# A change to a kernel

A Trainium2 kernel in raw Bass. Each change is traced through the code before it is run; then its result is given, and at the end why.

## The inputs

From the reference program:

~~~python
kernel_name = 'mk_flamingo_gated_d2_seqx_r8_5703f4'
~~~

The reference program's inputs, by name, type and shape:

~~~text
x: float32 [2, 512, 128]
ctx_768: float32 [2, 154, 96]
mask_BxS2_bk0: bool [2, 154]
g_xattn: float32 [2]
g_ffn: float32 [2]
L0_xattn_ln_x_g: float32 [96]
L0_xattn_ln_x_b: float32 [96]
L0_xattn_ln_l_g: float32 [128]
L0_xattn_ln_l_b: float32 [128]
L0_xattn_qn_g: float32 [64]
L0_xattn_kn_g: float32 [64]
L0_xattn_Wq: float32 [128, 128]
L0_xattn_Wkv: float32 [256, 96]
L0_xattn_Wlkv: float32 [256, 128]
L0_xattn_Wo: float32 [128, 128]
L0_xattn_bo: float32 [128]
L0_ffn_Wr: float32 [128, 8]
L0_ffn_Wg: float32 [8, 128, 512]
L0_ffn_Wu: float32 [8, 128, 512]
L0_ffn_Wd: float32 [8, 512, 128]
L1_xattn_wq: float32 [128, 128]
L1_xattn_bq: float32 [128]
L1_xattn_wk: float32 [96, 128]
L1_xattn_bk: float32 [128]
L1_xattn_wv: float32 [96, 128]
L1_xattn_bv: float32 [128]
L1_xattn_wo: float32 [128, 128]
L1_xattn_bo: float32 [128]
L1_ffn_Ws1: float32 [128, 512]
L1_ffn_bs1: float32 [512]
L1_ffn_Ws2: float32 [256, 128]
L1_ffn_bs2: float32 [128]
L1_ffn_We1: float32 [12, 128, 768]
L1_ffn_be1: float32 [12, 768]
L1_ffn_We2: float32 [12, 384, 128]
L1_ffn_be2: float32 [12, 128]
L1_ffn_Wr: float32 [128, 12]
L1_ffn_br: float32 [12]
~~~

## The kernel

This version passes the check below. Parts that the changes do not touch are left out, as marked.

~~~python
from contextlib import ExitStack
import concourse.bass as bass
from concourse import mybir
from concourse.alu_op_type import AluOpType as ALU
ACT = mybir.ActivationFunctionType
AX = mybir.AxisListType
F32 = mybir.dt.float32
F32R = mybir.dt.float32r
U8 = mybir.dt.uint8
I32 = mybir.dt.int32
P = 128
B, S, D = 2, 512, 128
T = B * S // P
TB = S // P
N = B * S
# ... lines 16 to 20 left out
E0, E1 = 8, 12
# ... lines 22 to 28 left out
COLS = 512
class Layer:
    def __init__(self, experts, blocks, function, shared_blocks):
        self.experts, self.blocks, self.function = experts, blocks, function
        self.shared_blocks = shared_blocks
        self.pairs = experts // 2
        self.steps = 4 * blocks
        self.all_experts = experts + (1 if shared_blocks else 0)
    def place(self, s, last):
        if last and s >= self.steps and self.shared_blocks:
            r = s - self.steps
            return 4 + r // self.shared_blocks, r % self.shared_blocks, self.shared_blocks
        return s // self.blocks, s % self.blocks, self.blocks
    def last_steps(self):
        return self.steps + 2 * self.shared_blocks
def flamingo(nc, A, out):
    with ExitStack() as ctx:
# ... lines 46 to 49 left out
        xres = sb("xres", [P, T, D])
        z = sb("z", [P, T, D])
        zT = sb("zT", [P, N])
        ident = sb("ident", [P, P])
        sel = sb("sel", [P, 13, P], F32R)
# ... lines 55 to 57 left out
        half = sb("half", [P, 32])
        stats = sb("stats", [P, T, 6])
        mv = sb("mv", [P, T, 2])
        rstd = sb("rstd", [P, T])
# ... lines 62 to 69 left out
        tg = sb("tg", [P, 4])
# ... lines 71 to 76 left out
        br = sb("br", [P, E1])
        wr0 = sb("wr0", [P, E0])
        wr1 = sb("wr1", [P, E1])
# ... lines 80 to 85 left out
        woT = sb("woT", [P, P])
        w1 = sb("w1", [P, 2, P])
# ... lines 88 to 90 left out
        be2 = sb("be2", [P, P])
# ... lines 92 to 94 left out
        mcol = sb("mcol", [P, 4])
        pad1 = sb("pad1", [P, 1])
        qkv = sb("qkv", [P, T, 3 * P])
# ... lines 98 to 111 left out
        small = sb("small", [P, 16, T * 12])
        comb_st = sb("comb_st", [P, T, P])
        combT = sb("combT", [P, N], F32R)
        comb_w = sb("comb_w", [P, T, 13])
        biases = sb("biases", [P, 2, 6])
        selp = sb("selp", [P, 2, P], F32R)
        selpk = sb("selpk", [P, P], F32R)
        raw = sb("raw", [P, 2, 1536])
# ... lines 120 to 133 stand in the diff
        const_ready, zeroed = sem("const_ready"), sem("zeroed")
        var_ready, rstd_ready, z_ready, zT_psum, zT_ready = (
            sem(n) for n in ("var_ready", "rstd_ready", "z_ready", "zT_psum", "zT_ready"))
# ... lines 137 to 144 left out
        mx_psum, mx_used, zh_ready, zl_ready = (sem(n) for n in ("mx_psum", "mx_used", "zh_ready", "zl_ready"))
# ... lines 146 to 149 left out
        beT_psum, beT_ready, yinit_psum, y_init = (sem(n) for n in ("beT_psum", "beT_ready", "yinit_psum", "y_init"))
        shift_staged, shift_psum, shift_ready = sem("shift_staged"), sem("shift_psum"), sem("shift_ready")
        scores_ready, probs_ready, pv_done = sem("scores_ready"), sem("probs_ready"), sem("pv_done")
        oT_ready, o_psum, res_ready = sem("oT_ready"), sem("o_psum"), sem("res_ready")
        route_psum, gap_ready, e_ready, comb_staged, comb_psum, comb_ready = (
            sem(n) for n in ("route_psum", "gap_ready", "e_ready", "comb_staged", "comb_psum", "comb_ready"))
        y_turned, y_added, out_done = sem("y_turned"), sem("y_added"), sem("out_done")
        ffn_sem = [{n: sem(f"{n}_{i}") for n in (
# ... lines 158 to 160 left out
        LAYERS = [Layer(E0, 4, ACT.Silu, 0), Layer(E1, 3, ACT.Gelu, 2)]
        def bcast(ap, *shape):
            return ap.broadcast_to(list(shape))
        def linked(eng, link):
            count = [0]
            def do(ins, wait=True):
                count[0] += 1
                ins.then_inc(link, 1)
                if wait:
                    eng.wait_ge(link, count[0])
# ... lines 171 to 174 left out
        q_s0 = q_s[:, 0:2048].rearrange("p (h n) -> p h n", h=H0)
        k_a0 = k_a[:, :].rearrange("p (s b h k) -> p s b h k", s=2, b=B, h=H0)
        k_b0 = k_b[:, :].rearrange("p (s b h k) -> p s b h k", s=2, b=B, h=H0)
        v_a0 = v_a[:, 0:2560].rearrange("p (t h c) -> p t h c", h=H0, c=P)
        v_b0 = v_b[:, 0:512].rearrange("p (b h c) -> p b h c", b=B, h=H0)
# ... lines 180 to 182 left out
        k_a1 = k_a[:, 0:4096].rearrange("p (b g j k) -> p b g j k", b=B, g=G1, j=4)
# ... lines 184 to 189 stand in the diff
            x_rows = A["x"].rearrange("b (t p) d -> p (b t) d", p=P)
            sp.dma_start(xres[:, :, :], x_rows).then_inc(x_in, 16)
# ... lines 192 to 194 left out
            for dst, src in (
# ... lines 196 to 199 left out
                sp.dma_start(dst, src).then_inc(w0_in, 16)
            for dst, src in (
# ... lines 202 to 211 left out
                sp.dma_start(dst, src).then_inc(vec_in, 16)
            sp.wait_ge(const_ready, 1)
            for b in range(B):
                sp.dma_start(mcol8[:, b:b + 1], A["mask_BxS2_bk0"][b, 0:P].unsqueeze(1)).then_inc(vec_in, 16)
                for j in range(H0):
                    sp.dma_start(mcol8[64 * j:64 * j + KR, 2 + b:3 + b],
                                 A["mask_BxS2_bk0"][b, P:CK].unsqueeze(1)).then_inc(vec_in, 16)
# ... lines 219 to 311 left out
        def _(pool):
# ... lines 313 to 325 left out
            def power(count, dst, exponents, x=None):
                pool.wait_ge(var_ready, count)
                pool.tensor_tensor(dst, dst if x is None else x, exponents, ALU.pow).then_inc(rstd_ready, 1)
# ... lines 329 to 355 left out
            def ffn(layer, between):
# ... lines 357 to 382 left out
                if layer == 1:
                    pool.wait_ge(beT_ready, 1)
                    pool.wait_ge(ffn_sem[0]["down_done"], LAYERS[0].pairs * LAYERS[0].steps + 2)
# ... lines 386 to 389 left out
                with pool.Fori(0, L.pairs - 1) as k:
                    for b in range(2):
                        used = L.steps * k + (b + 1) * 2 * L.blocks
                        pool.wait_ge(q["hid_ready"], used + 1)
# ... lines 394 to 399 left out
                for b in range(2):
                    used = L.steps * k + (b + 1) * 2 * L.blocks
                    if b == 0 and L.shared_blocks:
                        pool.wait_ge(q["hid_ready"], used + 1)
# ... lines 404 to 409 left out
                if L.shared_blocks:
# ... lines 411 to 417 stand in the diff
                pool.memset(v_a[:, :], 0.0).then_inc(zeroed, 1)
# ... lines 419 to 447 stand in the diff
                    act.wait_ge(q["hid_ready"], g + 2)
                    act.wait_ge(q["down_done"], g + 1)
                    copy(hh[:, s % 2, :], ps[:, 2 + s % 4, :]).then_inc(q["hh_ready"], 1)
                    if j == 0:
                        m, n = 4 * k + u, u % 2
# ... lines 453 to 489 stand in the diff
            copy(wcat[:, :], ps[:, 2, 0:3 * P])
            copy(wkvT[:, :], ps[0:DC, 3, 0:2 * P])
            copy(woT[:, :], ps[:, 3, 2 * P:3 * P]).then_inc(wT_ready, 1)
# ... lines 493 to 506 left out
            for m in range(2):
                act.wait_ge(zT_psum, m + 1)
                act.activation(zT[:, m * COLS:(m + 1) * COLS], ps[:, m, :], ACT.Identity,
                               scale=colv[:, 0:1], bias=colv[:, 1:2]).then_inc(zT_ready, 1)
# ... lines 511 to 514 left out
            for t in range(T):
                act.wait_ge(proj_psum, t + 1)
                copy(qkv[:, t, :], ps[:, t % 4, 0:3 * P]).then_inc(proj_used, 1)
# ... lines 518 to 530 left out
            for i in range(0, 16, 2):
                act.wait_ge(turn_psum, i + 1)
                copy(turned_to0(i), turned_bank0(i)).then_inc(turned_a, 1)
            for m in range(2):
                act.wait_ge(shift_psum, m + 1)
# ... lines 536 to 552 stand in the diff
            for t in range(T + 1):
# ... lines 554 to 556 left out
                if t >= 2:
                    act.wait_ge(q1_full_psum, t - 1)
# ... lines 559 to 594 stand in the diff
                    pe.wait_ge(q["y_used"], m + 1)
                    pe.matmul(ps[:, 6 + n, :], selp[:, b, :], combT[:, n * COLS:(n + 1) * COLS],
                              start=True, stop=True).then_inc(q["c_ready"], 1)
                def down(k, s, last):
                    u, j, blocks = L.place(s, last)
# ... lines 600 to 604 left out
                    pe.wait_ge(q["hl_ready"], g + 3)
                    w = slice((2 * blocks + j) * P, (2 * blocks + j + 1) * P)
                    bank = ps[:, 6 + n, :]
                    pe.matmul(bank, wl[:, b, w], hh[:, s % 2, :], start=(j == 0), stop=False)
                    pe.matmul(bank, wh[:, b, w], hl[:, s % 2, :], start=False, stop=False)
                    pe.matmul(bank, wh[:, b, w], hh[:, s % 2, :], start=False, stop=(j == blocks - 1))\
# ... lines 611 to 636 stand in the diff
                    scores(u, ps[:, u % 4, :]).then_inc(scores_ready, 1)
# ... lines 638 to 670 stand in the diff
                pe.wait_ge(q["y_summed"], units + 2)
                for t in range(T):
                    last = turn(ps[:, t // 4, t % 4 * P:(t % 4 + 1) * P], yT[:, t * P:(t + 1) * P])
# ... lines 674 to 682 left out
            turn(ps[:, 3, 2 * P:3 * P], wo0[:, :]).then_inc(wT_psum, 1)
            pe.wait_ge(ctx_in, 32)
            pe.wait_ge(cz_ready, 4)
            for bank, src in ((4, ctx_z), (5, ctx_rows)):
                for b in range(B):
# ... lines 688 to 694 stand in the diff
                last = pe.matmul(ps[:, 6 + m // 2, m % 2 * 256:m % 2 * 256 + 256], cT[:, m, :], wkvT[:, :],
                                 start=True, stop=True)
            last.then_inc(cproj_psum, 1)
            pe.wait_ge(zT_ready, 2)
# ... lines 699 to 705 left out
            for i in range(16):
                pe.wait_ge(staged, 2 if i < 4 else 3)
                if i >= 8:
                    done = turned_v if i % 2 else turned_a
                    pe.wait_ge(done, (i - 8) // 2 + 1)
# ... lines 711 to 728 left out
            for t in range(T):
                last = turn(ps[:, t // 4, t % 4 * P:(t % 4 + 1) * P], comb_st[:, t, :])
                if t % 4 == 3:
# ... lines 732 to 764 stand in the diff
            turn_result(0)
            pe.wait_ge(w1_in, N_W1)
            turn(ps[:, 7, 0:P], beR[:, :]).then_inc(beT_psum, 1)
# ... lines 768 to 772 left out
            for i in range(4):
                if i == 1:
                    pe.wait_ge(beT_ready, 1)
                for g in range(G1):
# ... lines 777 to 783 stand in the diff
                                 w1[:, 0, :], start=True, stop=True)
# ... lines 785 to 787 left out
            def turn_queries(t, bank, done):
# ... lines 789 to 791 left out
                last.then_inc(done, 1)
# ... lines 793 to 809 left out
            def scores1(u, bank):
# ... lines 811 to 814 left out
            def values1(u, p):
# ... lines 816 to 821 left out
                    v = v_a1[:, b, a, (4 * c + j) * P:(4 * c + j + 1) * P]
# ... lines 823 to 836 stand in the diff
            turn_result(1)
        @block.vector
        def _(dve):
            do = linked(dve, dve_link)
            def statistics(x, st, out_mv, parts):
                for i, (rows, m) in enumerate(parts):
# ... lines 843 to 855 stand in the diff
                dve.wait_ge(gate_ready, 1)
                dve.wait_ge(z_ready, T * (index + 1))
# ... lines 858 to 883 stand in the diff
                def row(i):
                    return small[:, i, 0:T]
                def over(i, n=experts):
# ... lines 887 to 898 stand in the diff
                    do(dve.tensor_tensor(v(3), v(source), over(13 + i), ALU.is_equal))
                    do(dve.tensor_tensor(v(3), v(3), first, ALU.mult))
# ... lines 901 to 904 left out
                dve.tensor_tensor(row(15), row(14), row(13), ALU.subtract).then_inc(gap_ready, 1)
# ... lines 906 to 913 left out
                cols = LAYERS[layer].all_experts
                w = comb_w[:, :, 0:cols]
                do(dve.tensor_tensor(comb_w[:, :, 0:experts], v(9), v(10), ALU.add))
                if cols > experts:
                    do(dve.tensor_copy(comb_w[:, :, experts:cols], tg[:, 3:4].unsqueeze(1).broadcast_to([P, T, 1])))
                do(dve.tensor_copy(comb_st[:, :, 0:cols].bitcast(F32R), w))
                dve.tensor_tensor(comb_st[:, :, LO:LO + cols].bitcast(F32R), w, comb_st[:, :, 0:cols], ALU.subtract)\
# ... lines 921 to 939 stand in the diff
                    dve.wait_ge(q["hh_ready"], g + 1)
                    dve.wait_ge(q["down_done"], g + 1)
                    dve.tensor_tensor(hl[:, s % 2, :], ps[:, 2 + s % 4, :], hh[:, s % 2, :].bitcast(F32),
                                      ALU.subtract).then_inc(q["hl_ready"], 1)
                def weigh(k, u, end):
                    m, n = 4 * k + u, u % 2
                    dve.wait_ge(q["down_done"], L.steps * k + end + 2)
# ... lines 947 to 965 stand in the diff
                    if j == blocks - 1:
                        weigh(k, u, s)
            def add_result(layer):
                for m in range(2):
                    dve.wait_ge(y_turned, 2 * layer + m + 1)
                    part = xres[:, 4 * m:4 * m + 4, :].rearrange("p t d -> p (t d)")
                    dve.tensor_tensor(part, part, ps[:, m, :], ALU.add).then_inc(y_added, 1)
# ... lines 973 to 977 left out
            dve.tensor_scalar(crstd[0:KR, 2:4], cmv[0:KR, 2:4, 1:2].rearrange("p a o -> p (a o)"), LN_EPS, None,
                              ALU.add).then_inc(var_ready, 1)
            dve.wait_ge(rstd_ready, 1)
            for m in range(4):
                rows = slice(0, P if m < 2 else KR)
# ... lines 983 to 989 stand in the diff
            do(dve.tensor_scalar(mcol[:, :], mcol8[:, :], BIG, -BIG, ALU.mult, ALU.add))
            do(dve.tensor_tensor(gqk[:, :], gq[:, :], gk[:, :], ALU.mult))
            do(dve.tensor_scalar(gqk[:, :], gqk[:, :], HD0 ** -0.5, None, ALU.mult))
# ... lines 993 to 997 left out
            dve.tensor_scalar(css[:, :, :], css[:, :, :], 1.0 / HD0, RMS_EPS2, ALU.mult, ALU.max).then_inc(var_ready, 1)
            dve.wait_ge(rstd_ready, 3)
            do(dve.tensor_tensor(ckeys, ckeys, crn[:, :, :].unsqueeze(3).broadcast_to([P, 4, H0, HD0]), ALU.mult))
            dve.wait_ge(zeroed, 5)
            for rows, blocks, heads in ((slice(0, P), slice(0, 2), slice(0, 2)),
                                        (slice(0, 64), slice(2, 4), slice(0, 1)), (slice(64, P), slice(2, 4), slice(1, 2))):
                src = ckeys[rows, blocks, heads, :]
# ... lines 1005 to 1015 left out
            dve.tensor_scalar(ss[:, :, :], ss[:, :, :], 1.0 / HD0, RMS_EPS2, ALU.mult, ALU.max).then_inc(var_ready, 1)
            dve.wait_ge(rstd_ready, 4)
# ... lines 1018 to 1046 left out
            pair = mx[:, :, 0:4].rearrange("p t (h i) -> p t h i", h=H0)
            do(dve.tensor_reduce(small[:, 0, 0:2 * T].rearrange("p (t h) -> p t h", t=T), pair, AX.X, ALU.max))
# ... lines 1049 to 1062 stand in the diff
                dve.wait_ge(kv1_psum, 1)
                do(dve.tensor_tensor(ckv[:, 2 * m:2 * m + 2, :], ps[:, 4 + m, :].rearrange("p (b c) -> p b c", b=B),
                                     b1[:, 1:3, :].rearrange("p a c -> p (a c)").unsqueeze(1).broadcast_to([P, B, 2 * P]),
                                     ALU.add))
            dve.wait_ge(zeroed, 11)
            for rows, blocks, j in [(slice(0, P), slice(0, 2), None)] + \
                    [(slice(32 * j, 32 * j + 32), slice(2, 4), j) for j in range(4)]:
                heads = slice(0, H1) if j is None else slice(j, H1, 4)
                src = ckv[rows, blocks, 0:P].rearrange("p m (h d) -> p m h d", h=H1)[:, :, heads, :]
                dst = st_k1[rows, blocks, heads, :]
# ... lines 1073 to 1082 left out
            for j in range(4):
                rows = slice(32 * j, 32 * j + 32)
                src = ckv[rows, 2:4, P:2 * P].rearrange("p b (g j d) -> p b g j d", g=G1, j=4)[:, :, :, j, :]
# ... lines 1086 to 1088 left out
            for m in range(2):
# ... lines 1090 to 1094 left out
                src = dst.rearrange("p t (h d) -> p t h d", h=H1)
# ... lines 1096 to 1100 left out
            for i in range(4):
                dve.wait_ge(k1_psum, i + 1)
                bank = ps[:, (6, 7, 4, 5)[i], :].rearrange("p (g k) -> p g k", g=G1)
                if i >= 2:
                    dve.tensor_copy(k_b1[:, i - 2, :, :], bank).then_inc(k1_ready, 1)
# ... lines 1106 to 1110 left out
            for t in range(T):
# ... lines 1112 to 1118 left out
                                          [:, :, 0:KR], AX.X, ALU.max).then_inc(mx1_used, 1)
                dve.wait_ge(mx1_used, 5 * t + 5)
# ... lines 1121 to 1130 stand in the diff
_INS = ["x", "ctx_768", "mask_BxS2_bk0", "g_xattn", "g_ffn", "L0_xattn_ln_x_g", "L0_xattn_ln_x_b",
        "L0_xattn_ln_l_g", "L0_xattn_ln_l_b", "L0_xattn_qn_g", "L0_xattn_kn_g", "L0_xattn_Wq", "L0_xattn_Wkv",
# ... lines 1133 to 1150 left out
~~~

## The check

Each version is built for the chip and then run in the instruction-level simulator with its race detector on. The run must end, and the outputs must be finite and agree with the reference within bounds. A version can fail by a data race, a semaphore race, a deadlock, NaN or inf, wrong values, a read of memory that it has not written, or a refusal by the build. The simulator fills memory that was never written with NaN and refuses most reads of bytes that still belong to an earlier tile.

## Change 1, to the kernel above

~~~diff
--- before.py
+++ after.py
@@ -120,14 +120,15 @@
         wh = sb("wh", [P, 2, 1536], F32R)
         wl = sb("wl", [P, 2, 1536], F32R)
         zh, zl = q_s[:, 0:N], q_s[:, N:2 * N]
+        free = qkv[:, :, :].rearrange("p t c -> p (t c)")
         hh = q_s[:, 2 * N:3 * N].rearrange("p (a n) -> p a n", a=2)
         hl = q_s[:, 3 * N:4 * N].rearrange("p (a n) -> p a n", a=2)
-        act_out = qkv[:, :, :].rearrange("p t c -> p (t c)")[:, 0:N].rearrange("p (a n) -> p a n", a=2)
-        yT = qkv[:, :, :].rearrange("p t c -> p (t c)")[:, 2 * N:3 * N]
+        act_out = free[:, 0:N].rearrange("p (a n) -> p a n", a=2)
+        yT = free[:, 2 * N:3 * N]
         oT = zT
         cbs = probs[:, 0:2, :]
         ytmp = probs[:, 2:4, :]
-        rcp = act_out
+        rcp = z[0:64, TB:T, :].rearrange("p t d -> p (t d)")
         ps = ctx.enter_context(nc.psum_tensor("ps", [P, BANKS, COLS], F32))
         dve_link, act_link, pool_link = sem("dve_link"), sem("act_link"), sem("pool_link")
         x_in, ctx_in, w0_in, vec_in, w1_in = (sem(n) for n in ("x_in", "ctx_in", "w0_in", "vec_in", "w1_in"))
@@ -184,6 +185,10 @@
         k_b1 = k_b[:, :].rearrange("p (b g k) -> p b g k", b=B, g=G1)
         v_a1 = v_a[:, :].rearrange("p (b a c) -> p b a c", b=B, a=2)
         v_b1 = v_b[:, :].rearrange("p (b a c) -> p b a c", b=B, a=2)
+        OWN = (5, 7)
+        PROJECT0, TURN0, ROUTE0 = 14, 17, 20
+        PROJECT1, TURN1, ROUTE1 = 25, 31, 35
+        LEAD = 3
         block = ctx.enter_context(nc.Block())
         @block.sync
         def _(sp):
@@ -411,7 +416,8 @@
                     for n in range(2):
                         add_y(4 * k + 4 + n, n)
             def before_layer0():
-                power(5, rstd[:, :], half[:, 0:T])
+                power(5, rstd[:, 0:TB], half[:, 0:TB])
+                power(6, rstd[:, TB:T], half[:, 0:TB])
                 do(pool.memset(yT[:, :], 0.0))
                 pool.sem_inc(ffn_sem[0]["y_summed"], 2)
                 pool.memset(stage[:, :], 0.0).then_inc(zeroed, 1)
@@ -419,29 +425,34 @@
                 pool.memset(v_b[:, :], 0.0).then_inc(zeroed, 1)
                 pool.memset(k_a[:, :].bitcast(F32), 0.0).then_inc(zeroed, 1)
             def before_layer1():
-                power(7, rstd[:, :], half[:, 0:T])
+                power(8, rstd[:, 0:TB], half[:, 0:TB])
+                power(9, rstd[:, TB:T], half[:, 0:TB])
                 pool.wait_ge(y_init, 2)
                 pool.sem_inc(ffn_sem[1]["y_summed"], 2)
             ffn(0, before_layer0)
-            power(6, rstd[:, :], half[:, 0:T])
+            power(7, rstd[:, :], half[:, 0:T])
             ffn(1, before_layer1)
         @block.scalar
         def _(act):
             def copy(dst, src):
                 return act.activation(dst, src, ACT.Copy)
+            def gate(layer, k, s, last):
+                L, q = LAYERS[layer], ffn_sem[layer]
+                u, j, blocks = L.place(s, last)
+                g = L.steps * k + s
+                act.wait_ge(q["g_ready"], g + 1)
+                act.wait_ge(q["hid_ready"], max(g, 1) if isinstance(g, int) else g)
+                bias = 0.0
+                if layer == 1:
+                    act.wait_ge(q["up_split"], 2 * k + u // 2 + 1)
+                    bias = biases[:, (u // 2) % 2, blocks + j:blocks + j + 1]
+                act.activation(act_out[:, s % 2, :], ps[:, s % 2, :], L.function, bias=bias)\
+                    .then_inc(q["act_ready"], 1)
+            def first_gates(layer):
+                for s in range(2):
+                    gate(layer, 0, s, False)
             def ffn(layer):
                 L, q = LAYERS[layer], ffn_sem[layer]
-                def gate(k, s, last):
-                    u, j, blocks = L.place(s, last)
-                    g = L.steps * k + s
-                    act.wait_ge(q["g_ready"], g + 1)
-                    act.wait_ge(q["hid_ready"], max(g, 1) if isinstance(g, int) else g)
-                    bias = 0.0
-                    if layer == 1:
-                        act.wait_ge(q["up_split"], 2 * k + u // 2 + 1)
-                        bias = biases[:, (u // 2) % 2, blocks + j:blocks + j + 1]
-                    act.activation(act_out[:, s % 2, :], ps[:, s % 2, :], L.function, bias=bias)\
-                        .then_inc(q["act_ready"], 1)
                 def high(k, s, last):
                     u, j, blocks = L.place(s, last)
                     g = L.steps * k + s
@@ -453,37 +464,37 @@
                         act.wait_ge(q["c_ready"], m + 1)
                         act.wait_ge(q["y_used"], m + 1)
                         copy(cbs[:, n, :], ps[:, 6 + n, :]).then_inc(q["c_copied"], 1)
-                gate(0, 0, False)
                 with act.Fori(0, L.pairs - 1) as k:
                     for s in range(L.steps):
-                        gate(k, s + 1, False)
+                        gate(layer, k, s + 2, False)
                         high(k, s, False)
                 k = L.pairs - 1
                 for s in range(L.last_steps()):
-                    if s + 1 < L.last_steps():
-                        gate(k, s + 1, True)
+                    if s + 2 < L.last_steps():
+                        gate(layer, k, s + 2, True)
                     high(k, s, True)
-            def exponentials(units, base, bias_of):
+            def exponentials(units, base, bias_of, between):
                 for u in range(units):
+                    if u in between:
+                        between[u]()
                     act.wait_ge(scores_ready, base + u + 1)
                     if u >= 4:
                         act.wait_ge(pv_done, base + u - 3)
                     act.activation(probs[:, u % 4, :], ps[:, u % 4, :], ACT.Exp, bias=bias_of(u))\
                         .then_inc(probs_ready, 1)
-            def turned_tokens(count, first_bank, parts):
-                for m in range(2):
-                    act.wait_ge(zT_psum, count + m + 1)
-                    cols = slice(m * COLS, (m + 1) * COLS)
-                    copy(zT[:, cols], ps[:, first_bank + m, :]).then_inc(zT_ready, 1)
-                    if parts:
-                        copy(zh[:, cols], ps[:, first_bank + m, :]).then_inc(zh_ready, 1)
+            def turned_tokens(index, m, bank, parts):
+                act.wait_ge(zT_psum, 2 * index + m + 1)
+                cols = slice(m * COLS, (m + 1) * COLS)
+                copy(zT[:, cols], ps[:, bank, :]).then_inc(zT_ready, 1)
+                if parts:
+                    copy(zh[:, cols], ps[:, bank, :]).then_inc(zh_ready, 1)
             def gap_exponential(count):
                 act.wait_ge(gap_ready, count)
                 act.activation(small[:, 15, 0:T], small[:, 15, 0:T], ACT.Exp).then_inc(e_ready, 1)
             def combine_columns(count):
                 for m in range(2):
                     act.wait_ge(comb_psum, count + m + 1)
-                    copy(combT[:, m * COLS:(m + 1) * COLS], ps[:, 5 + m, :]).then_inc(comb_ready, 1)
+                    copy(combT[:, m * COLS:(m + 1) * COLS], ps[:, OWN[m], :]).then_inc(comb_ready, 1)
             act.wait_ge(vec_in, N_VEC)
             act.activation(tg[:, :], gates[:, :], ACT.Tanh).then_inc(gate_ready, 1)
             act.wait_ge(wT_psum, 1)
@@ -536,17 +547,19 @@
                 copy(combT[:, m * COLS:(m + 1) * COLS], ps[:, m, :]).then_inc(shift_ready, 1)
             def bias0(u):
                 b, r = divmod(u, 11)
-                if r == 10:
+                if r == 0:
                     return mcol[:, 2 + b:3 + b]
-                return mcol[:, b:b + 1] if r % 5 == 0 else 0.0
-            exponentials(22, 0, bias0)
-            turned_tokens(2, 2, True)
+                return mcol[:, b:b + 1] if r % 5 == 1 else 0.0
+            exponentials(22, 0, bias0, {TURN0 + 2: lambda: turned_tokens(1, 0, OWN[0], True)})
+            first_gates(0)
+            turned_tokens(1, 1, OWN[1], True)
             gap_exponential(1)
             combine_columns(0)
             ffn(0)
             act.wait_ge(beT_psum, 1)
             copy(beT[:, :], ps[:, 7, 0:76]).then_inc(beT_ready, 1)
-            turned_tokens(4, 0, False)
+            for m in range(2):
+                turned_tokens(2, m, m, False)
             def queries(done, t):
                 copy(q_s1[:, :, t * P:(t + 1) * P], ps[:, 6 if done is q1_turned else 7, :]
                      .rearrange("p (g k) -> p g k", g=G1)).then_inc(done, 1)
@@ -559,36 +572,42 @@
                     queries(q1_full, t - 2)
             act.wait_ge(q1_full_psum, T)
             queries(q1_full, T - 1)
-            exponentials(40, 22, lambda u: pad1[:, :] if u % 5 == 4 else 0.0)
-            turned_tokens(6, 2, True)
+            exponentials(40, 22, lambda u: pad1[:, :] if u % 5 == 4 else 0.0,
+                         {TURN1 + 2: lambda: turned_tokens(3, 0, OWN[0], True)})
+            first_gates(1)
+            turned_tokens(3, 1, OWN[1], True)
             gap_exponential(2)
             combine_columns(2)
             for m in range(2):
                 act.wait_ge(yinit_psum, m + 1)
-                copy(yT[:, m * COLS:(m + 1) * COLS], ps[:, (4, 7)[m], :]).then_inc(y_init, 1)
+                copy(yT[:, m * COLS:(m + 1) * COLS], ps[:, OWN[m], :]).then_inc(y_init, 1)
             ffn(1)
         @block.tensor
         def _(pe):
             def turn(dst, src, rows=P):
                 return pe.transpose(dst, src, ident[0:rows, 0:rows])
+            def up(layer, k, s, last):
+                L, q = LAYERS[layer], ffn_sem[layer]
+                u, j, blocks = L.place(s, last)
+                g = L.steps * k + s
+                e, b, n = 2 * k + u // 2, (u // 2) % 2, u % 2
+                if j == 0 and n == 0:
+                    pe.wait_ge(q["up_split"], e + 1)
+                if not isinstance(g, int) or g >= 2:
+                    pe.wait_ge(q["act_ready"], g - 1)
+                    pe.wait_ge(q["hl_ready"], g - 1)
+                cols = slice(n * COLS, (n + 1) * COLS)
+                for bank, at, done in ((s % 2, layer, "g_ready"), (2 + s % 4, 1 - layer, "u_ready")):
+                    w = slice((at * blocks + j) * P, (at * blocks + j + 1) * P)
+                    pe.matmul(ps[:, bank, :], wl[:, b, w], zh[:, cols], start=True, stop=False)
+                    pe.matmul(ps[:, bank, :], wh[:, b, w], zl[:, cols], start=False, stop=False)
+                    pe.matmul(ps[:, bank, :], wh[:, b, w], zh[:, cols], start=False, stop=True)\
+                        .then_inc(q[done], 1)
+            def first_ups(layer):
+                for s in range(LEAD):
+                    up(layer, 0, s, False)
             def ffn(layer):
                 L, q = LAYERS[layer], ffn_sem[layer]
-                def up(k, s, last):
-                    u, j, blocks = L.place(s, last)
-                    g = L.steps * k + s
-                    e, b, n = 2 * k + u // 2, (u // 2) % 2, u % 2
-                    if j == 0 and n == 0:
-                        pe.wait_ge(q["up_split"], e + 1)
-                    if not isinstance(g, int) or g >= 2:
-                        pe.wait_ge(q["act_ready"], g - 1)
-                        pe.wait_ge(q["hl_ready"], g - 1)
-                    cols = slice(n * COLS, (n + 1) * COLS)
-                    for bank, at, done in ((s % 2, layer, "g_ready"), (2 + s % 4, 1 - layer, "u_ready")):
-                        w = slice((at * blocks + j) * P, (at * blocks + j + 1) * P)
-                        pe.matmul(ps[:, bank, :], wl[:, b, w], zh[:, cols], start=True, stop=False)
-                        pe.matmul(ps[:, bank, :], wh[:, b, w], zl[:, cols], start=False, stop=False)
-                        pe.matmul(ps[:, bank, :], wh[:, b, w], zh[:, cols], start=False, stop=True)\
-                            .then_inc(q[done], 1)
                 def spread(m, e, b, n):
                     if n == 0:
                         pe.wait_ge(q["w_split"], e + 1)
@@ -611,26 +630,22 @@
                         .then_inc(q["down_done"], 1)
                     if j == blocks - 1 and not (last and s + 1 == L.last_steps()):
                         spread(m + 1, 2 * k + (u + 1) // 2, ((u + 1) // 2) % 2, (u + 1) % 2)
-                LEAD = 3
-                for s in range(LEAD):
-                    up(0, s, False)
                 spread(0, 0, 0, 0)
                 with pe.Fori(0, L.pairs - 1) as k:
                     for s in range(L.steps):
-                        up(k, s + LEAD, False)
+                        up(layer, k, s + LEAD, False)
                         down(k, s, False)
                 k = L.pairs - 1
                 for s in range(L.last_steps()):
                     if s + LEAD < L.last_steps():
-                        up(k, s + LEAD, True)
+                        up(layer, k, s + LEAD, True)
                     down(k, s, True)
-            def turn_tokens(index, first_bank):
-                for t in range(T):
+            def turn_tokens(index, m, bank):
+                for t in range(TB * m, TB * m + TB):
                     pe.wait_ge(z_ready, T * index + t + 1)
-                    last = turn(ps[:, first_bank + t // 4, t % 4 * P:(t % 4 + 1) * P], z[:, t, :])
-                    if t % 4 == 3:
-                        last.then_inc(zT_psum, 1)
-            def attend(units, base, scores, values):
+                    last = turn(ps[:, bank, t % TB * P:(t % TB + 1) * P], z[:, t, :])
+                last.then_inc(zT_psum, 1)
+            def attend(units, base, scores, values, between):
                 def score(u):
                     if u >= 4:
                         pe.wait_ge(probs_ready, base + u - 3)
@@ -638,33 +653,38 @@
                 score(0)
                 score(1)
                 for u in range(units):
+                    if u in between:
+                        between[u]()
                     if u + 2 < units:
                         score(u + 2)
                     pe.wait_ge(probs_ready, base + u + 1)
                     values(u, probs[:, u % 4, :]).then_inc(pv_done, 1)
-            def project_out(layer, w):
-                for t in range(T):
-                    if t % 4 == 0:
-                        pe.wait_ge(oT_ready, 4 * layer + 2 * (t // 4) + 2)
-                    last = pe.matmul(ps[:, t // 4, t % 4 * P:(t % 4 + 1) * P], oT[:, t * P:(t + 1) * P], w,
+            def project_out(layer, m, w):
+                pe.wait_ge(oT_ready, 4 * layer + 2 * m + 2)
+                for t in range(TB * m, TB * m + TB):
+                    last = pe.matmul(ps[:, OWN[m], t % TB * P:(t % TB + 1) * P], oT[:, t * P:(t + 1) * P], w,
                                      start=True, stop=True)
-                    if t % 4 == 3:
-                        last.then_inc(o_psum, 1)
-            def route(layer, w, experts):
-                pe.wait_ge(zT_ready, 4 + 4 * layer)
-                for t in range(T):
-                    last = pe.matmul(ps[:, 4, t * 16:t * 16 + experts], zT[:, t * P:(t + 1) * P], w,
+                last.then_inc(o_psum, 1)
+            def turn_attended(layer, m):
+                pe.wait_ge(res_ready, 2 * layer + m + 1)
+                turn_tokens(2 * layer + 1, m, OWN[m])
+            def route(layer, m, w, experts):
+                pe.wait_ge(zT_ready, 4 * layer + 2 + m + 1)
+                for t in range(TB * m, TB * m + TB):
+                    last = pe.matmul(ps[:, OWN[m] - 1, t * 16:t * 16 + experts], zT[:, t * P:(t + 1) * P], w,
                                      start=True, stop=True)
                 last.then_inc(route_psum, 1)
             def turn_combine(layer):
                 pe.wait_ge(comb_staged, layer + 1)
                 for t in range(T):
-                    last = turn(ps[:, 5 + t // 4, t % 4 * P:(t % 4 + 1) * P], comb_st[:, t, :])
-                    if t % 4 == 3:
+                    last = turn(ps[:, OWN[t // TB], t % TB * P:(t % TB + 1) * P], comb_st[:, t, :])
+                    if t % TB == TB - 1:
                         last.then_inc(comb_psum, 1)
+            def wait_parts(layer, m):
+                pe.wait_ge(zh_ready, 2 * layer + m + 1)
+                pe.wait_ge(zl_ready, 2 * layer + m + 1)
             def before_experts(layer):
-                pe.wait_ge(zh_ready, 2 * layer + 2)
-                pe.wait_ge(zl_ready, 2 * layer + 2)
+                wait_parts(layer, 1)
                 pe.wait_ge(comb_ready, 2 * layer + 2)
             def turn_result(layer):
                 q, units = ffn_sem[layer], 2 * LAYERS[layer].all_experts
@@ -688,7 +708,8 @@
                     turn(ps[0:DC, bank, b * P:(b + 1) * P], src[:, b, :])
                     last = turn(ps[0:DC, bank, 2 * P + 32 * b:2 * P + 32 * b + KR], src[0:KR, 2 + b, :], KR)
             last.then_inc(cT_psum, 1)
-            turn_tokens(0, 0)
+            for m in range(2):
+                turn_tokens(0, m, m)
             pe.wait_ge(wT_ready, 1)
             pe.wait_ge(cT_ready, 1)
             for m in range(4):
@@ -732,33 +753,34 @@
                     last.then_inc(shift_psum, 1)
             def scores0(u, bank):
                 b, r = divmod(u, 11)
-                heads = (0, 1) if r == 10 else (r // 5,)
+                h, block = divmod(r - 1, 5)
                 n = slice(b * COLS, (b + 1) * COLS)
-                for i, h in enumerate(heads):
+                for i, h in enumerate((0, 1) if r == 0 else (h,)):
                     for part in range(2):
-                        k = k_b0[:, part, b, h, :] if r == 10 else k_a0[:, part, b, h, r % 5 * P:(r % 5 + 1) * P]
-                        last = pe.matmul(bank, k, q_s0[:, h, n], start=(i == 0 and part == 0), stop=False)
-                if r == 10:
-                    last = pe.matmul(bank, selpk[:, :], combT[:, n], start=False, stop=True)
-                else:
-                    last = pe.matmul(bank, sel[:, heads[0], :], combT[:, n], start=False, stop=True)
-                return last
+                        k = k_b0[:, part, b, h, :] if r == 0 else k_a0[:, part, b, h, block * P:(block + 1) * P]
+                        pe.matmul(bank, k, q_s0[:, h, n], start=(i == 0 and part == 0), stop=False)
+                return pe.matmul(bank, selpk[:, :] if r == 0 else sel[:, h, :], combT[:, n], start=False, stop=True)
             def values0(u, p):
                 b, r = divmod(u, 11)
-                if r < 10:
-                    return pe.matmul(ps[:, 4 + 2 * b + r // 5, :], v_a0[:, 5 * b + r % 5, r // 5, :], p,
-                                     start=(r % 5 == 0), stop=False, skip_group_check=True)
+                if r > 0:
+                    h, block = divmod(r - 1, 5)
+                    return pe.matmul(ps[:, 4 + 2 * b + h, :], v_a0[:, 5 * b + block, h, :], p,
+                                     start=False, stop=(block == 4), skip_group_check=True)
                 for h in range(H0):
-                    last = pe.matmul(ps[:, 4 + 2 * b + h, :], v_b0[:, b, h, :], p, start=False, stop=True,
+                    last = pe.matmul(ps[:, 4 + 2 * b + h, :], v_b0[:, b, h, :], p, start=True, stop=False,
                                      skip_group_check=True)
                 return last
             pe.wait_ge(const_ready, 4)
             pe.wait_ge(shift_ready, 2)
             pe.wait_ge(kv_ready, 2)
-            attend(22, 0, scores0, values0)
-            project_out(0, woT[:, :])
-            turn_tokens(1, 2)
-            route(0, wr0[:, :], E0)
+            attend(22, 0, scores0, values0,
+                   {PROJECT0: lambda: project_out(0, 0, woT[:, :]), TURN0: lambda: turn_attended(0, 0),
+                    ROUTE0: lambda: route(0, 0, wr0[:, :], E0)})
+            wait_parts(0, 0)
+            first_ups(0)
+            project_out(0, 1, woT[:, :])
+            turn_attended(0, 1)
+            route(0, 1, wr0[:, :], E0)
             turn_combine(0)
             before_experts(0)
             ffn(0)
@@ -777,7 +799,8 @@
                     last = turn(ps[:, (6, 7, 4, 5)[i], g * P:(g + 1) * P],
                                 st_k1[:, i, 4 * g:4 * g + 4, :].rearrange("p h c -> p (h c)"))
                 last.then_inc(k1_psum, 1)
-            turn_tokens(2, 0)
+            for m in range(2):
+                turn_tokens(2, m, m)
             pe.wait_ge(zT_ready, 6)
             for t in range(T):
                 last = pe.matmul(ps[:, 2 + t // 4, t % 4 * P:(t % 4 + 1) * P], zT[:, t * P:(t + 1) * P],
@@ -823,14 +846,18 @@
                 return pe.matmul(ps[:, 4 + 2 * b + a, :], v, p, start=(c == 0 and j == 0), stop=(c == 1 and j == 4))
             pe.wait_ge(q1_full, T)
             pe.wait_ge(mx1_used, 5 * T)
-            attend(40, 22, scores1, values1)
-            project_out(1, w1[:, 1, :])
-            turn_tokens(3, 2)
-            route(1, wr1[:, :], E1)
+            attend(40, 22, scores1, values1,
+                   {PROJECT1: lambda: project_out(1, 0, w1[:, 1, :]), TURN1: lambda: turn_attended(1, 0),
+                    ROUTE1: lambda: route(1, 0, wr1[:, :], E1)})
+            wait_parts(1, 0)
+            first_ups(1)
+            project_out(1, 1, w1[:, 1, :])
+            turn_attended(1, 1)
+            route(1, 1, wr1[:, :], E1)
             turn_combine(1)
             before_experts(1)
             for m in range(2):
-                pe.matmul(ps[:, (4, 7)[m], :], be2[:, :], combT[:, m * COLS:(m + 1) * COLS].bitcast(F32),
+                pe.matmul(ps[:, OWN[m], :], be2[:, :], combT[:, m * COLS:(m + 1) * COLS].bitcast(F32),
                           start=True, stop=True).then_inc(yinit_psum, 1)
             pe.wait_ge(y_init, 2)
             ffn(1)
@@ -843,13 +870,15 @@
                     do(dve.bn_stats(st[0:rows, m, :], x[0:rows, m, :]), i == len(parts) - 1)
                 for i, (rows, m) in enumerate(parts):
                     do(dve.bn_aggr(out_mv[0:rows, m, :], st[0:rows, m, :]), i == len(parts) - 1)
-            def normalize(index, twice=False):
-                statistics(xres, stats, mv, [(P, t) for t in range(T)])
-                var = mv[:, :, 1:2].rearrange("p t o -> p (t o)")
+            def variance(tiles, twice=False):
+                statistics(xres, stats, mv, [(P, t) for t in tiles])
+                part = slice(tiles[0], tiles[-1] + 1)
+                var = mv[:, part, 1:2].rearrange("p t o -> p (t o)")
                 a, c = (1 + LN_EPS, LN_EPS * LN_EPS) if twice else (1.0, LN_EPS)
-                dve.tensor_scalar(rstd[:, :], var, a, c, ALU.mult, ALU.add).then_inc(var_ready, 1)
-                dve.wait_ge(rstd_ready, (2, 5, 6, 7)[index])
-                for t in range(T):
+                dve.tensor_scalar(rstd[:, part], var, a, c, ALU.mult, ALU.add).then_inc(var_ready, 1)
+            def scale_tokens(tiles, count):
+                dve.wait_ge(rstd_ready, count)
+                for t in tiles:
                     dve.tensor_scalar(z[:, t, :], xres[:, t, :], mv[:, t, 0:1], rstd[:, t:t + 1],
                                       ALU.subtract, ALU.mult).then_inc(z_ready, 1)
             def add_bias(index, bias):
@@ -858,26 +887,66 @@
                 do(dve.scalar_tensor_tensor(out=xres[:, :, :], in0=bias.unsqueeze(1).broadcast_to([P, T, D]),
                                             scalar=tg[:, index // 2:index // 2 + 1], in1=xres[:, :, :],
                                             op0=ALU.mult, op1=ALU.add))
-            def divide_by_sums(layer, units):
-                for b in range(B):
-                    dve.wait_ge(pv_done, 22 * layer + units * (b + 1))
-                    for i in range(2):
-                        bank = ps[:, 4 + 2 * b + i, :]
-                        do(dve.reciprocal(rcp[0:64, i, :], bank[64:P, :]))
-                        dve.tensor_tensor(oT[64 * i:64 * i + 64, b * COLS:(b + 1) * COLS], bank[0:64, :],
-                                          rcp[0:64, i, :], ALU.mult).then_inc(oT_ready, 1)
-            def add_attention(layer):
-                for m in range(2):
-                    dve.wait_ge(o_psum, 2 * layer + m + 1)
-                    part = xres[:, 4 * m:4 * m + 4, :].rearrange("p t d -> p (t d)")
-                    do(dve.scalar_tensor_tensor(out=part, in0=ps[:, m, :], scalar=tg[:, layer:layer + 1],
-                                                in1=part, op0=ALU.mult, op1=ALU.add))
-            def low_tokens(layer):
-                for m in range(2):
-                    dve.wait_ge(zh_ready, 2 * layer + m + 1)
-                    cols = slice(m * COLS, (m + 1) * COLS)
-                    dve.tensor_tensor(zl[:, cols], ps[:, 2 + m, :], zh[:, cols].bitcast(F32), ALU.subtract)\
-                        .then_inc(zl_ready, 1)
+            def divide_by_sums(layer, b, i):
+                dve.wait_ge(pv_done, (11 * b + (6, 11)[i], 22 + 20 * b + 10 * (i + 1))[layer])
+                bank = ps[:, 4 + 2 * b + i, :]
+                before = 4 * layer + 2 * b + i
+                if before:
+                    dve.wait_ge(oT_ready, before)
+                do(dve.reciprocal(rcp, bank[64:P, :]))
+                dve.tensor_tensor(oT[64 * i:64 * i + 64, b * COLS:(b + 1) * COLS], bank[0:64, :],
+                                  rcp, ALU.mult).then_inc(oT_ready, 1)
+            def add_attention(layer, m):
+                dve.wait_ge(o_psum, 2 * layer + m + 1)
+                part = xres[:, 4 * m:4 * m + 4, :].rearrange("p t d -> p (t d)")
+                dve.scalar_tensor_tensor(out=part, in0=ps[:, OWN[m], :], scalar=tg[:, layer:layer + 1],
+                                         in1=part, op0=ALU.mult, op1=ALU.add).then_inc(res_ready, 1)
+                dve.wait_ge(res_ready, 2 * layer + m + 1)
+            def low_tokens(layer, m):
+                dve.wait_ge(zh_ready, 2 * layer + m + 1)
+                cols = slice(m * COLS, (m + 1) * COLS)
+                dve.tensor_tensor(zl[:, cols], ps[:, OWN[m], :], zh[:, cols].bitcast(F32), ALU.subtract)\
+                    .then_inc(zl_ready, 1)
+            def logits(layer, m, experts):
+                dve.wait_ge(route_psum, 2 * layer + m + 1)
+                tiles = slice(TB * m, TB * m + TB)
+                src = ps[:, OWN[m] - 1, 0:T * 16].rearrange("p (t e) -> p t e", t=T)[:, tiles, 0:experts]
+                dst = small[:, 0, 0:T * experts].rearrange("p (t e) -> p t e", t=T)[:, tiles, :]
+                if layer == 0:
+                    do(dve.tensor_copy(dst, src))
+                else:
+                    do(dve.tensor_tensor(dst, src, br[:, :].unsqueeze(1).broadcast_to([P, TB, experts]), ALU.add))
+            def multiply(layer, k, s, last):
+                bank = ps[:, 2 + s % 4, :]
+                L, q = LAYERS[layer], ffn_sem[layer]
+                u, j, blocks = L.place(s, last)
+                g = L.steps * k + s
+                dve.wait_ge(q["act_ready"], g + 1)
+                dve.wait_ge(q["u_ready"], g + 1)
+                if layer == 0:
+                    ins = dve.tensor_tensor(bank, bank, act_out[:, s % 2, :], ALU.mult)
+                else:
+                    ins = dve.scalar_tensor_tensor(
+                        out=bank, in0=bank, scalar=biases[:, (u // 2) % 2, j:j + 1],
+                        in1=act_out[:, s % 2, :], op0=ALU.add, op1=ALU.mult)
+                ins.then_inc(q["hid_ready"], 1)
+            def attended(layer, experts, count):
+                for i in range(2):
+                    divide_by_sums(layer, 0, i)
+                add_attention(layer, 0)
+                variance(range(0, TB))
+                scale_tokens(range(0, TB), count)
+                logits(layer, 0, experts)
+                low_tokens(layer, 0)
+                for i in range(2):
+                    divide_by_sums(layer, 1, i)
+                multiply(layer, 0, 0, False)
+                add_attention(layer, 1)
+                variance(range(TB, T))
+                multiply(layer, 0, 1, False)
+                scale_tokens(range(TB, T), count + 1)
+                low_tokens(layer, 1)
+                logits(layer, 1, experts)
             def choose(layer, experts):
                 def v(i, n=experts):
                     return small[:, i, 0:T * n].rearrange("p (t e) -> p t e", t=T)
@@ -887,12 +956,7 @@
                     return small[:, i, 0:T].unsqueeze(2).broadcast_to([P, T, n])
                 first = rev[:, 0:experts].unsqueeze(1).broadcast_to([P, T, experts])
                 dve.wait_ge(const_ready, 7)
-                dve.wait_ge(route_psum, layer + 1)
-                logits = ps[:, 4, 0:T * 16].rearrange("p (t e) -> p t e", t=T)[:, :, 0:experts]
-                if layer == 0:
-                    do(dve.tensor_copy(v(0), logits))
-                else:
-                    do(dve.tensor_tensor(v(0), logits, br[:, :].unsqueeze(1).broadcast_to([P, T, experts]), ALU.add))
+                if layer == 1:
                     do(dve.tensor_scalar(v(0), v(0), 1.0 / TAU, None, ALU.mult))
                 for i, source in ((0, 0), (1, 5)):
                     do(dve.tensor_reduce(row(13 + i), v(source), AX.X, ALU.max))
@@ -921,19 +985,6 @@
                     .then_inc(comb_staged, 1)
             def ffn(layer):
                 L, q = LAYERS[layer], ffn_sem[layer]
-                def multiply(k, s, last):
-                    bank = ps[:, 2 + s % 4, :]
-                    u, j, blocks = L.place(s, last)
-                    g = L.steps * k + s
-                    dve.wait_ge(q["act_ready"], g + 1)
-                    dve.wait_ge(q["u_ready"], g + 1)
-                    if layer == 0:
-                        ins = dve.tensor_tensor(bank, bank, act_out[:, s % 2, :], ALU.mult)
-                    else:
-                        ins = dve.scalar_tensor_tensor(
-                            out=bank, in0=bank, scalar=biases[:, (u // 2) % 2, j:j + 1],
-                            in1=act_out[:, s % 2, :], op0=ALU.add, op1=ALU.mult)
-                    ins.then_inc(q["hid_ready"], 1)
                 def low(k, s):
                     g = L.steps * k + s
                     dve.wait_ge(q["hid_ready"], g + 2)
@@ -947,19 +998,17 @@
                     dve.wait_ge(q["c_copied"], m + 3)
                     dve.wait_ge(q["y_summed"], m + 1)
                     dve.tensor_tensor(ytmp[:, n, :], ps[:, 6 + n, :], cbs[:, n, :], ALU.mult).then_inc(q["y_used"], 1)
-                multiply(0, 0, False)
-                multiply(0, 1, False)
                 low(0, 0)
                 with dve.Fori(0, L.pairs - 1) as k:
                     for s in range(1, L.steps + 1):
-                        multiply(k, s + 1, False)
+                        multiply(layer, k, s + 1, False)
                         low(k, s)
                         if s % L.blocks == 0:
                             weigh(k, s // L.blocks - 1, s)
                 k, total = L.pairs - 1, L.last_steps()
                 for s in range(1, total + 1):
                     if s + 1 < total:
-                        multiply(k, s + 1, True)
+                        multiply(layer, k, s + 1, True)
                     if s < total:
                         low(k, s)
                     u, j, blocks = L.place(s - 1, True)
@@ -983,7 +1032,8 @@
                 dve.tensor_scalar(ctx_z[rows, m, :], ctx_rows[rows, m, :], cmv[rows, m, 0:1], crstd[rows, m:m + 1],
                                   ALU.subtract, ALU.mult).then_inc(cz_ready, 1)
             dve.wait_ge(x_in, 16)
-            normalize(0, twice=True)
+            variance(range(T), twice=True)
+            scale_tokens(range(T), 2)
             dve.wait_ge(vec_in, N_VEC)
             add_bias(0, bo0[:, :])
             do(dve.tensor_scalar(maskB[:, :, :].rearrange("p b k -> p (b k)"), mask8[:, :], BIG, -BIG, ALU.mult, ALU.add))
@@ -1049,14 +1099,12 @@
             dve.wait_ge(zeroed, 1)
             dve.tensor_scalar(comb_st[:, :, 0:2].bitcast(F32R), small[:, 0, 0:2 * T].rearrange("p (t h) -> p t h", t=T),
                               -1.0, None, ALU.mult).then_inc(shift_staged, 1)
-            divide_by_sums(0, 11)
-            add_attention(0)
-            normalize(1)
-            low_tokens(0)
+            attended(0, E0, 5)
             choose(0, E0)
             ffn(0)
             add_result(0)
-            normalize(2)
+            variance(range(T))
+            scale_tokens(range(T), 7)
             dve.wait_ge(w1_in, N_W1)
             add_bias(2, b1[:, 3, :])
             for m in range(2):
@@ -1121,10 +1169,7 @@
                 do(dve.tensor_tensor(small[:, t % 2, 0:H1], mx[:, t, 0:H1], mx[:, t, H1:2 * H1], ALU.max))
                 dve.tensor_scalar(st_q1[:, t, :, 24:25].rearrange("p h o -> p (h o)").bitcast(F32R),
                                   small[:, t % 2, 0:H1], -1.0, None, ALU.mult).then_inc(shift1_staged, 1)
-            divide_by_sums(1, 20)
-            add_attention(1)
-            normalize(3)
-            low_tokens(1)
+            attended(1, E1, 8)
             choose(1, E1)
             ffn(1)
             add_result(1)
~~~

### Trace

1. The hunks in order.
 - Buffers: `free` names the flat `qkv`, `act_out` and `yT` keep their ranges, and `rcp` moves to `z[0:64, TB:T, :]`, 64 x 512 fp32.
 - Constants: `OWN = (5, 7)`, the unit numbers, and `LEAD`.
 - Pool: `power` is split into token halves, with counts 5, 6, then 7, then 8, 9.
 - ACT: `gate` leaves `ffn` and runs two steps ahead; `exponentials` gets `between`; token, combine and y-init copies use banks 5 and 7.
 - PE: `up` leaves `ffn` and `first_ups` runs before the second half's projection. Projection, turning and routing are per half. Layer 0 places the shared context block first (r == 0).
 - DVE: `attended` interleaves halves, and `multiply` of steps 0 and 1 moves into it.

2. `rcp`: who else uses z tiles 4..7? `turn_tokens(0, 1)` and `turn_tokens(2, 1)` read them before each attention, and DVE starts with a `pv_done` wait on the later PE stream. Only one buffer exists now, so `dve.wait_ge(oT_ready, before)` with before = 1, 2, 3, then 4..7 makes each reciprocal follow the previous product. `scale_tokens(range(TB, T), ...)` overwrites it only after `o_psum`, which PE posts after `oT_ready` 4 or 8. During the second batch, PE's earlier turn reads z tiles 0..3 only. The shapes match at [64, 512].

3. Layer 0 order. For u = 0, r = 0: `values0` starts banks 4 and 5; u = 1..5 add head 0, u = 6..10 add head 1. At u = 11 banks 6 and 7 start; u = 12..16 and 17..21 follow. `divide_by_sums` waits 6, 11, 17, 22, exactly the last unit of each bank. The mask bias follows: r == 0 takes column 2 + b; r = 1 and 6 are block 0. For r == 0 the name h ends as 1 but `selpk` is chosen. Can banks 5 and 7, started earlier now, still have readers? `shift_ready` 2 follows ACT's turned copies on its in-order queue and DVE's staging of the shift, which follows the mx reductions. The lines that post `kv_ready` are left out.

4. First half, layer 0. PE at u = 14 waits `oT_ready` 2 and writes bank 5, whose divisor has been read. DVE adds, posts `res_ready` 1, sends `var_ready` 5, and z tiles give `z_ready` 9..12. PE at u = 17 turns them into bank 5 and posts `zT_psum` 3. ACT at u = 19 waits for 3 = 2*1 + 0 + 1. PE at u = 20 waits `zT_ready` 3 and routes into bank 4. Is there a cycle? PE's turn before unit 17 needs probabilities only through 17; ACT has issued 18. At u = 19 PE needs `probs_ready` 20, which ACT gives after the copy, whose `zT_psum` PE already posted. No cycle closes.

5. Does that early copy destroy live data? `oT = zT`, columns 0:512, was read by the projection before `o_psum`. `zh` 0:512 is head 0, batch 0 of `q_s0`; `zl` 0:512 is q_s 1024:1536, head 1, batch 0. Units 0..10 have consumed both; batch 1 uses 512:1024 and 1536:2048. Layer 1 repeats this with 20 units per batch and `TURN1 + 2` = 33. The `q_s1` definition is left out, though its writes take groups of tokens; hence the same half is dead if groups are outer.

6. `first_ups(0)`: s = 0, 1, 2 give u = 0, n = 0 in both layers (4 and 3 blocks), so only `zh[:, 0:512]` and `zl[:, 0:512]` are read, after `wait_parts(layer, 0)`. Banks: gates 0, 1, 0; values 2, 3, 4. Score banks are free because `values(21)` waited `probs_ready` 22. Bank 4 held logits; DVE runs `logits` with a linked wait before `low_tokens`, so `zl_ready` 1 implies the read is over.

7. Does `up` at s = 2 deadlock on `hl_ready` 1, when `low` comes only after `choose`? `down(g)` waits `hl_ready` g + 3 although it needs only g + 1 results, so the passing code must carry an offset of 2. Likewise `low` waits `hid_ready` g + 2, an offset of 1, which also serves gate 0's `max(g, 1)`. Neither offset is posted in the printed bodies of DVE's `ffn`; the posting line is left out. With offsets, s = 2 needs only `act_ready` 1 beyond them, and ACT's gates 0 and 1 run straight after the exponentials.

8. Does Pool's `power(6)` sit ahead of `up_split` 1? `between` is invoked in lines left out. If the first split preceded it, nothing waits; the printed lines do not show it otherwise. The memsets of `v_a`, `v_b` and `k_a` come after `power(6)`, whose `var_ready` 6 follows `o_psum` 2 and therefore all attention reads.

9. Second half: DVE `multiply(0)` waits for ACT and PE, neither needing DVE beyond `zl_ready` 1. PE then projects into bank 7 on `oT_ready` 4; bank 7's divisor read is done. Routing uses bank 6, also read. `turn_combine` uses 5 and 7 after `comb_staged`, behind all DVE reads. Pre-computed results in banks 0..4 are untouched by these; y-init moved from banks 4 and 7 to 5 and 7, which leaves bank 4 intact. The Trainium skill forbids two engines in one bank and quadrant together; each handover above has a wait.

10. Steady state: ACT issues `gate(s + 2)`, then `high(s)`. Gate 2 needs `g_ready` 3 and `hid_ready` 2, that is `multiply(0)`. Gate 3 needs `up(3)`, which needs `act_ready` 2. Gate 4 needs `up(4)` after `down(0)`, which needs `low(0)` after `high(0)`, issued earlier on ACT. A middle gate g waits `hid_ready` g, so `act_out[g % 2]` has been consumed by `multiply(g - 2)`. The last Fori trip issues gates up to the next pair's s = 1; the tail resumes at s + 2 = 2 and stops at `last_steps()`. Counts agree.

11. Remaining counts: layer 1 waits `oT_ready` 6 and 8, `zT_ready` 7 and 8, `z_ready` 25..32, `rstd_ready` 8 and 9, `route_psum` 3 and 4; each matches its producers. `logits` reads only columns of its own four tiles, so unwritten columns are not touched. Its `small` row 0 is written and read by DVE with linked waits.

12. `divide_by_sums` in layer 1 takes ten units per bank. The unit mapping is left out, but `stop=(c == 1 and j == 4)` fits ten per a when a is outer.

13. Forecast: pass. The riskiest new access is the up matmul into bank 4, closed by `zl_ready` behind the logits read. The doubt left is the unseen place of `between` and of the initial increments, where a deadlock could hide.

Verdict before the run: it passes the check (chance of passing: 79 in 100).

### Result

The version passed the check.

## Why change 1 passed

A near version failed with a data race:

~~~text
RaceCondition: Single-core race (core 0)
WRITE(z) without proper synchronization with prior op READ(z) which is DVE instruction #135, but this WRITE is only synchronized with DVE instructions through #134.
Prior Instruction I-3497 : DVE TensorTensor wait:S[dve_link]>=82 out=[dt.float32@zT_set:[[1024, 64], [1, 512]]] in=[dt.float32@ps_set+2048:[[4096, 64], [1, 512]], dt.float32@z_set+512:[[1024, 64], [1, 512]]] op=AluOpType.mult  update:S[oT_ready]++1
Current Instruction I-3499 : DVE Reciprocal wait:S[pv_done]>=11 out=[dt.float32@z_set+512:[[1024, 64], [1, 512]]] in=[dt.float32@ps_set+264704:[[4096, 64], [1, 512]]]  update:S[dve_link]++1
~~~

From that version to this one:

~~~diff
--- before.py
+++ after.py
@@ -449,6 +449,7 @@
                 act.activation(act_out[:, s % 2, :], ps[:, s % 2, :], L.function, bias=bias)\
                     .then_inc(q["act_ready"], 1)
-            def first_gate(layer):
-                gate(layer, 0, 0, False)
+            def first_gates(layer):
+                for s in range(2):
+                    gate(layer, 0, s, False)
             def ffn(layer):
                 L, q = LAYERS[layer], ffn_sem[layer]
@@ -466,10 +467,10 @@
                 with act.Fori(0, L.pairs - 1) as k:
                     for s in range(L.steps):
-                        gate(layer, k, s + 1, False)
+                        gate(layer, k, s + 2, False)
                         high(k, s, False)
                 k = L.pairs - 1
                 for s in range(L.last_steps()):
-                    if s + 1 < L.last_steps():
-                        gate(layer, k, s + 1, True)
+                    if s + 2 < L.last_steps():
+                        gate(layer, k, s + 2, True)
                     high(k, s, True)
             def exponentials(units, base, bias_of, between):
@@ -551,5 +552,5 @@
                 return mcol[:, b:b + 1] if r % 5 == 1 else 0.0
             exponentials(22, 0, bias0, {TURN0 + 2: lambda: turned_tokens(1, 0, OWN[0], True)})
-            first_gate(0)
+            first_gates(0)
             turned_tokens(1, 1, OWN[1], True)
             gap_exponential(1)
@@ -574,5 +575,5 @@
             exponentials(40, 22, lambda u: pad1[:, :] if u % 5 == 4 else 0.0,
                          {TURN1 + 2: lambda: turned_tokens(3, 0, OWN[0], True)})
-            first_gate(1)
+            first_gates(1)
             turned_tokens(3, 1, OWN[1], True)
             gap_exponential(2)
@@ -890,4 +891,7 @@
                 dve.wait_ge(pv_done, (11 * b + (6, 11)[i], 22 + 20 * b + 10 * (i + 1))[layer])
                 bank = ps[:, 4 + 2 * b + i, :]
+                before = 4 * layer + 2 * b + i
+                if before:
+                    dve.wait_ge(oT_ready, before)
                 do(dve.reciprocal(rcp, bank[64:P, :]))
                 dve.tensor_tensor(oT[64 * i:64 * i + 64, b * COLS:(b + 1) * COLS], bank[0:64, :],
~~~

The place most easily broken is `rcp`. The change turns a buffer with a slot per `i`, `rcp[0:64, i, :]` in `act_out`, into one 64 x 512 area in z tiles 4..7, so every `dve.reciprocal(rcp, ...)` after the first overwrites the area that the preceding product read.

What keeps it right is `before = 4 * layer + 2 * b + i` with `dve.wait_ge(oT_ready, before)`: values 1, 2, 3 in layer 0 and 4..7 in layer 1. Each product posts `oT_ready`.

The near version lacks those lines. Its message names the pair: I-3497, the product reading bank 4 and `z_set+512` (b = 0, i = 0), and I-3499, the reciprocal of bank 5 writing `z_set+512`. I-3499 waits only for `pv_done` 11, which PE posts. The product is DVE instruction #135, and DVE is ordered only through #134.

The deciding rule is the message's: a write after a read on the Vector engine needs a wait or an explicit drain that covers the read. The Vector engine skill page measures only read-after-write there. In the kernel before the change, the slots alternated, and the linked reciprocal of the other slot, issued after the product, lay before each reuse.

The later overwrite by `scale_tokens(range(TB, T), ...)` stands behind `o_psum`, which follows `oT_ready` 4 or 8.

On a chip. No chip run of this version is shown, and a pass in the simulator leaves that open.

The trace in hindsight. The forecast was right. Step 2 decided it: it saw that only one buffer exists and closed the reuse with `oT_ready` 1, 2, 3, then 4..7, which recounts. Step 13 ranked the bank 4 matmul as riskiest; the near run failed at `rcp` instead, which step 2 had closed.

Steps 7 and 8 rested on left-out lines (the starting increments and the place of `between`), step 5 on the layout of `q_s1`, and step 12 on the layer 1 unit mapping. The pass settles the deadlock doubt of steps 7 and 8 for the simulator, and shows no race or wrong value from the assumptions of steps 5 and 12.

To carry over. When a change folds alternating scratch slots into one on the Vector engine, check that each rewrite waits on a semaphore posted by the last reader or by a later compute instruction of that engine, or stands behind an explicit drain of it; a wait on another engine's progress covers that read only where that engine had itself waited for it.
